# A change to a kernel

A Trainium2 kernel in Tile for eight cores. Each change is traced through the code before it is run; then its result is given, and at the end why.

## The inputs

From the reference program:

~~~python
kernel_name = 'mk_adaln_d1_jaxref_r4_e992a8'
~~~

The reference program's inputs, by name, type and shape, before any split over the cores:

~~~text
L0_attn_x: bfloat16 [2, 2048, 256]
L0_attn_Wq: bfloat16 [256, 256]
L0_attn_bq: bfloat16 [256]
L0_attn_Wk: bfloat16 [256, 256]
L0_attn_bk: bfloat16 [256]
L0_attn_Wv: bfloat16 [256, 256]
L0_attn_bv: bfloat16 [256]
L0_attn_Wo: bfloat16 [256, 256]
L0_attn_bo: bfloat16 [256]
L0_ffn_norm_gamma: bfloat16 [256]
L0_ffn_slot_norm_gamma: bfloat16 [256]
L0_ffn_slot_embeds: bfloat16 [8, 128, 256]
L0_ffn_w1: bfloat16 [8, 256, 1024]
L0_ffn_b1: bfloat16 [8, 1024]
L0_ffn_w2: bfloat16 [8, 1024, 256]
L0_ffn_b2: bfloat16 [8, 256]
L0_c: bfloat16 [2, 256]
L0_wmod: bfloat16 [256, 1536]
~~~

## The kernel

This version passes the check below. Parts that the changes do not touch are left out, as marked.

~~~python
import concourse.bass as bass
import concourse.tile as tile
from concourse import mybir
F32 = mybir.dt.float32
BF = mybir.dt.bfloat16
F16 = mybir.dt.float16
ALU = mybir.AluOpType
ACT = mybir.ActivationFunctionType
AX = mybir.AxisListType
GROUPS = [list(range(8))]
U = 307
UP = 308
# ... lines 13 to 31 left out
def kernel(tc, ins, outs):
    nc = tc.nc
    V, S, G, T, SP = nc.vector, nc.scalar, nc.gpsimd, nc.tensor, nc.sync
    x, out = ins["L0_attn_x"], outs[0]
    def dump(name, ap):
        if name in DBG:
            d = nc.dram_tensor(name, list(ap.shape), ap.dtype)
            SP.dma_start(out=d[tuple(slice(None) for _ in ap.shape)], in_=ap)
    pid = SP.partition_id()
    import contextlib
# ... lines 42 to 53 stand in the diff
        for i, n in enumerate(("L0_attn_Wq", "L0_attn_Wk", "L0_attn_Wv")):
# ... lines 55 to 64 stand in the diff
        SP.dma_start(out=gn_r[:, 0, :], in_=ins["L0_ffn_norm_gamma"][:].unsqueeze(0))
        SP.dma_start(out=gn_r[:, 1, :], in_=ins["L0_ffn_slot_norm_gamma"][:].unsqueeze(0))
        gcol = cst.tile([128, 2], BF, name="gcol")
        SP.dma_start(out=gcol[:], in_=ins["L0_ffn_norm_gamma"][:].rearrange("(c p) -> p c", p=128))
        Wo = cst.tile([128, 4, 256], BF, name="Wo")
        G.memset(Wo[:], 0.0)
# ... lines 71 to 78 stand in the diff
        SP.dma_start(out=w2[:], in_=ins["L0_ffn_w2"][0].rearrange("(c p) m -> p c m", p=128))
        b1c = cst.tile([128, 8], BF, name="b1c")
        SP.dma_start(out=b1c[:], in_=ins["L0_ffn_b1"][0].rearrange("(c p) -> p c", p=128))
        b2r = cst.tile([1, 256], BF, name="b2r")
        SP.dma_start(out=b2r[:], in_=ins["L0_ffn_b2"][0].unsqueeze(0))
        xs = cst.tile([128, 4, 256], BF, name="xs")
        SP.dma_start(out=xs[:], in_=x[0, bass.ds((pid % 4) * 512, 512), :].rearrange("(t p) d -> p t d", p=128))
        ident_f = cst.tile([128, 128], F32, name="ident_f")
        G.memset(ident_f[:], 1.0)
        G.affine_select(out=ident_f[:], in_=ident_f[:], compare_op=ALU.is_equal, fill=0.0, base=0,
                        pattern=[[-1, 128]], channel_multiplier=1)
        ident = cst.tile([128, 128], BF, name="ident")
        G.tensor_copy(ident[:], ident_f[:])
        ident_h = cst.tile([128, 128], F16, name="ident_h")
        G.tensor_copy(ident_h[:], ident_f[:])
        tri = cst.tile([128, 128], BF, name="tri")
        G.memset(tri[:], 1.0)
        G.affine_select(out=tri[:], in_=tri[:], compare_op=ALU.is_gt, fill=0.0, base=0,
                        pattern=[[1, 128]], channel_multiplier=-1)
        ones_b = cst.tile([128, 128], BF, name="ones_b")
        G.memset(ones_b[:], 1.0)
        ones_f = cst.tile([128, 128], F32, name="ones_f")
        G.memset(ones_f[:], 1.0)
        mean_f = cst.tile([128, 128], F32, name="mean_f")
        G.memset(mean_f[:], 1.0 / 256.0)
        hm = cst.tile([128, 4], F32, name="hm")
        G.memset(hm[:], 1.0)
        G.affine_select(out=hm[:], in_=hm[:], compare_op=ALU.is_ge, fill=0.0, base=0,
                        pattern=[[-32, 4]], channel_multiplier=1)
        G.affine_select(out=hm[:], in_=hm[:], compare_op=ALU.is_ge, fill=0.0, base=31,
                        pattern=[[32, 4]], channel_multiplier=-1)
        blk = cst.tile([128, 4, 32], BF, name="blk")
        G.tensor_copy(blk[:], hm[:].unsqueeze(2).broadcast_to([128, 4, 32]))
        hm32 = cst.tile([128, 4], F32, name="hm32")
        G.tensor_scalar(hm32[:], hm[:], 1.0 / 32.0, None, ALU.mult)
        pidx = cst.tile([128, 1], F32, name="pidx")
        G.iota(pidx[:], pattern=[[0, 1]], base=0, channel_multiplier=1, allow_small_or_imprecise_dtypes=True)
        hst = cst.tile([128, 4], F32, name="hst")
        G.iota(hst[:], pattern=[[32, 4]], base=0, channel_multiplier=0, allow_small_or_imprecise_dtypes=True)
        iof = cst.tile([128, UP], F32, name="iof")
        G.iota(iof[:], pattern=[[1, UP]], base=0, channel_multiplier=0, allow_small_or_imprecise_dtypes=True)
# ... lines 120 to 136 stand in the diff
        gam = cst.tile([128, 2, 256], F32, name="gam")
        G.memset(Qp[:, :, :, 48:64], 0.0)
# ... lines 139 to 150 stand in the diff
            for i in range(2):
                S.activation(sc[:, i:i + 1], cT[:, i:i + 1], ACT.Copy, scale=sg[:, i:i + 1])
# ... lines 153 to 181 stand in the diff
            va = pa.tile([128, 16], F32, name="va")
            vd = pa.tile([128, 16], F32, name="vd")
            rstd = pa.tile([128, 16], F32, name="rstd")
            rq = pa.tile([128, 16], F32, name="rq")
            V.tensor_tensor(va[:], st[:, :, 2], st[:, :, 5], ALU.add)
            V.tensor_tensor(vd[:], st[:, :, 1], st[:, :, 4], ALU.subtract)
            V.scalar_tensor_tensor(vd[:], vd[:], 0.25, vd[:], ALU.mult, ALU.mult)
            V.scalar_tensor_tensor(va[:], va[:], 1.0 / 256.0, vd[:], ALU.mult, ALU.add)
            S.activation(va[:], va[:], ACT.Sqrt, bias=eps[:])
            V.reciprocal(rstd[:], va[:])
            V.tensor_scalar(rq[:], rstd[:], 0.25, None, ALU.mult)
# ... lines 193 to 206 stand in the diff
            G.memset(Kp[:, :, :, :, 48:64], 0.0)
# ... lines 208 to 214 stand in the diff
                pq = ps.tile([128, 2, 2, 256], F32, name="pq", tag="pq", bufs=2)
                pqs[c] = pq
                for a_ in range(2):
                    for i in range(2):
                        t = 8 * a_ + 2 * c + i
                        ts = slice(128 * t, 128 * t + 128)
                        for dc in range(2):
                            T.matmul(pq[:, a_, i, 0:192], lhsT=XT[:, dc, ts], rhs=whi[:, dc, :], start=(dc == 0), stop=False)
                            T.matmul(pq[:, a_, i, 0:128], lhsT=XT[:, dc, ts], rhs=wlo[:, dc, :], start=False, stop=(dc == 1))
            def finish_(c):
                pq = pqs[c]
                tc2 = slice(2 * c, 2 * c + 2)
                sh = [128, 2, 2, 64]
                rb = rstd[:].rearrange("p (a t) -> p a t", a=2)[:, :, tc2].unsqueeze(3).broadcast_to(sh)
                rqb = rq[:].rearrange("p (a t) -> p a t", a=2)[:, :, tc2].unsqueeze(3).broadcast_to(sh)
                qc, kc = q32[:, :, tc2, :], k32[:, 0:2, tc2, :]
                V.tensor_tensor(kc, pq[:, :, :, 64:128], rb, ALU.mult)
                V.tensor_tensor(qc, pq[:, :, :, 0:64], rqb, ALU.mult)
                for a_ in range(2):
                    for i in range(2):
                        t = 8 * a_ + 2 * c + i
                        S.activation(Vt[:, t, :, 0:16], pq[:, a_, i, 128:192].rearrange("p (h d) -> p h d", h=4), ACT.Copy,
# ... lines 237 to 243 stand in the diff
                    S.copy(d4[:, :, :, 0:16], s4)
# ... lines 245 to 251 stand in the diff
                        for a_ in range(n):
                            for i in range(2):
                                j = 2 * (n * pr + a_) + i
# ... lines 255 to 266 stand in the diff
                    T.matmul(px_[:, dc, :], lhsT=X[:, t, 128 * dc:128 * dc + 128], rhs=r3[:, t, :], start=(t == 0), stop=(t == 15))
            xb = pa.tile([128, 2], F32, name="xb")
            xbb = pa.tile([128, 2, 2], F32, name="xbb")
            V.tensor_copy(xbb[:], px_[:])
            V.tensor_tensor(xb[:], xbb[:, :, 0], xbb[:, :, 1], ALU.add)
            xhl = pa.tile([128, 2, 2], BF, name="xhl")
            V.tensor_scalar(xb[:], xb[:], 1.0 / 2048.0, None, ALU.mult)
            V.tensor_copy(xhl[:, 0, :], xb[:])
            V.tensor_tensor(xhl[:, 1, :], xb[:], xhl[:, 0, :], ALU.subtract)
            pkb = ps.tile([128, 64], F32, name="pkb", tag="small", bufs=2)
            n = 0
            for hl in range(2):
                for dc in range(2):
                    T.matmul(pkb[:], lhsT=xhl[:, hl, dc:dc + 1].broadcast_to([128, 128]), rhs=whi[:, dc, 64:128],
                             start=(n == 0), stop=False)
                    T.matmul(pkb[:], lhsT=xhl[:, hl, dc:dc + 1].broadcast_to([128, 128]), rhs=wlo[:, dc, 64:128],
                             start=False, stop=(n == 3))
# ... lines 284 to 289 stand in the diff
            pb = ps.tile([128, 128], F32, name="pb", tag="small", bufs=2)
            for j, o in enumerate((0, 128)):
                n = 0
                for hl in range(2):
                    for dc in range(2):
                        T.matmul(pb[:, 64 * j:64 * j + 64], lhsT=sahl[:, hl, dc:dc + 1].broadcast_to([128, 128]),
                                 rhs=Wraw[:, dc, o:o + 64], start=(n == 0), stop=False)
                        n += 1
                T.matmul(pb[:, 64 * j:64 * j + 64], lhsT=ones_b[0:1, :], rhs=brow[:, 64 * j:64 * j + 64],
                         start=False, stop=True)
            biasq = pa.tile([128, 64], F32, name="biasq")
            V.tensor_scalar(biasq[:], pb[:, 0:64], 0.25, None, ALU.mult)
            V.tensor_copy(biasv[:], pb[:, 64:128])
            finish_(0)
            proj(2)
            finish_(1)
            turn_(0)
            proj(3)
            finish_(2)
            turn_(1)
# ... lines 310 to 320 stand in the diff
        bo_g = cst.tile([1, 256], BF, name="bo_g")
        gcf = cst.tile([128, 2], F32, name="gcf")
        m4 = cst.tile([128, 4], F32, name="m4")
        m4b = cst.tile([128, 4, 32], F32, name="m4b")
        with tc.sbuf_pool(name="pb_", bufs=2) as pbp, tc.psum_pool(name="psb", bufs=2) as ps:
            def spread(g):
# ... lines 327 to 329 left out
                if g < 3:
                    cs = slice(128 * t0, 128 * (t0 + n))
                    for h in range(4):
                        SP.dma_start(out=mrow[h, cs].rearrange("(t p) -> p t", p=128), in_=MxG[g][:, h, :])
                    for h in range(4):
                        SP.dma_start(out=Rs[32 * h:32 * h + 32, cs], in_=mrow[h:h + 1, cs].broadcast_to([32, 128 * n]))
                mv = MxG[g][:].rearrange("p h t -> p t h")
                ng = pbp.tile([128, n, 4], F32, name="ng", tag=f"ng{n}")
                G.tensor_scalar(ng[:], mv, -1.0, None, ALU.mult)
                G.tensor_copy(Qp[:, t0:t0 + n, :, 48], ng[:])
                G.tensor_tensor(Qp[:, t0:t0 + n, :, 49], ng[:], Qp[:, t0:t0 + n, :, 48], ALU.subtract)
# ... lines 341 to 349 stand in the diff
                    for hh in range(2):
                        h = 2 * pr + hh
                        rows = slice(64 * hh, 64 * hh + 64)
# ... lines 353 to 363 stand in the diff
                        V.tensor_tensor_reduce(out=jk[:], in0=pbt[:], in1=rl[:], scale=1.0, scalar=-3.0e38,
                                               op0=ALU.add, op1=ALU.max, accum_out=MxG[t // 5][:, h, t % 5:t % 5 + 1])
# ... lines 366 to 381 stand in the diff
        NA = 1088
        ND = 2048 - NA
        with tc.sbuf_pool(name="pc_", bufs=1) as pcp, tc.psum_pool(name="psc", bufs=1) as ps:
            pm4 = ps.tile([128, 2, 128], F32, name="pm4", tag="pm4")
            T.matmul(pm4[:, 0, :], lhsT=m4b[:].rearrange("p h i -> p (h i)"), rhs=ident_f[:], start=True, stop=True)
            Mb = pcp.tile([128, 4, 32], F32, name="Mb")
            V.tensor_copy(Mb[:], MxG[3][:].broadcast_to([128, 4, 32]))
            T.matmul(pm4[:, 1, :], lhsT=Mb[:].rearrange("p h i -> p (h i)"), rhs=ident_f[:], start=True, stop=True)
            S.copy(Rs[:, 1920:2048], pm4[:, 1, :])
# ... lines 391 to 394 left out
            V.tensor_scalar(lo[:], hi[:], -1.0 / 32.0, -1e-20, ALU.mult, ALU.add)
            V.tensor_scalar(stp[:], hi[:], lo[:], 1.0 / 32.0, ALU.subtract, ALU.mult)
# ... lines 397 to 399 left out
            V.scalar_tensor_tensor(th[:], jcol[:], stp[:], lo[:], ALU.mult, ALU.add)
            for it in range(NPASS):
                ca = pcp.tile([128, 1], F32, name="ca", tag="ca", bufs=2)
                S.activation(jnk2[:], Rs[:, ND:2048], ACT.Sign, scale=-1.0, bias=th[:], accum_out=ca[:])
                cnt = pcp.tile([128, 1], F32, name="cnt", tag="cnt", bufs=2)
                V.tensor_scalar(jnk[:], Rs[:, 0:ND], th[:], 0.0, ALU.is_ge, ALU.add, accum_out=cnt[:])
# ... lines 406 to 414 left out
                if it < NPASS - 1:
                    th = pcp.tile([128, 1], F32, name="th", tag="th", bufs=2)
                    V.scalar_tensor_tensor(th[:], pn[:], stp[:], pre[:], ALU.mult, ALU.add)
                lo2 = pcp.tile([128, 1], F32, name="lo2", tag="lo2", bufs=2)
                V.scalar_tensor_tensor(lo2[:], pn[:], stp[:], lo[:], ALU.mult, ALU.add)
# ... lines 420 to 422 left out
            V.tensor_scalar(lo4[:], hm32[:], lo[:], None, ALU.mult)
            pth = ps.tile([128, 4], F32, name="pth", tag="pn", bufs=2)
            T.matmul(pth[:], lhsT=ones_f[:], rhs=lo4[:], start=True, stop=True)
            sel = pcp.tile([128, 4, 16], BF, name="sel")
            V.tensor_tensor(sel[:], Mx[:], pth[:].unsqueeze(2).broadcast_to([128, 4, 16]), ALU.is_ge)
            cum = pcp.tile([128, 4, 17], BF, name="cum")
            V.memset(cum[:, :, 0:1], 0.0)
            for h in range(4):
                V.tensor_tensor_scan(cum[:, h, 1:17], ones_f[:, 0:16], sel[:, h, :], 0.0, ALU.mult, ALU.add)
            pr_ = ps.tile([128, 64], F32, name="pr_", tag="pn", bufs=2)
            T.matmul(pr_[:], lhsT=tri[:], rhs=sel[:].rearrange("p h t -> p (h t)"), start=True, stop=False)
            T.matmul(pr_[:], lhsT=ones_b[:], rhs=cum[:, :, 0:16], start=False, stop=True)
            selb = pcp.tile([128, 64], F32, name="selb")
            V.tensor_scalar(selb[:], sel[:].rearrange("p h t -> p (h t)"), -BIG, BIG - 1024.0, ALU.mult, ALU.add)
# ... lines 437 to 447 stand in the diff
                        T.matmul(pm[:], lhsT=shl[:, hl, kc:kc + 1].broadcast_to([128, 128]),
                                 rhs=wmod[:, kc, 512 + 512 * half:1024 + 512 * half], start=(n == 0), stop=(n == 3))
                        n += 1
                o = 256 * half
                S.activation(ga_[:], pm[:, o:o + 256], ACT.Abs)
                S.copy(gr[:], pm[:, o:o + 256])
                if half == 0:
                    S.copy(modb[:, 256:512], pm[:, 256:512])
                else:
                    S.activation(modb[:, 512:768], pm[:, 0:256], ACT.Copy, bias=1.0)
                G.tensor_scalar(ga_[:], ga_[:], 0.25, None, ALU.max)
# ... lines 459 to 561 stand in the diff
                pt = ps.tile([128, 1024], BF, name="pt", tag="tr", bufs=2)
# ... lines 563 to 568 stand in the diff
                cc.remote_dma_broadcast_einops(rcv[:], aT[:], remote_sem=sem, rearrange="R p (S f) -> S p R f", sizes={"S": 8})
                cc.wait_inc(sem, 16, acquire=[rcv[:]])
            b4 = (pidT // 4) * 4
            st = pcp.tile([128, 4, 6], F32, name="st")
            mv_ = pcp.tile([128, 4, 2], F32, name="mv_")
            rs4 = pcp.tile([128, 4], F32, name="rs4")
# ... lines 575 to 579 left out
            for tp in range(2):
                tp2 = slice(2 * tp, 2 * tp + 2)
                for tt in (2 * tp, 2 * tp + 1):
                    py = ps.tile([128, 256], F32, name="py", tag="py", bufs=2)
                    T.matmul(py[:], lhsT=ones_b[0:1, :], rhs=bo_g[:], start=True, stop=False)
                    T.matmul(py[:], lhsT=ident[:], rhs=xs[:, tt, :], start=False, stop=False)
# ... lines 586 to 588 left out
                    V.bn_stats(st[:, tt, :], py[:])
                    S.copy(x1[:, tt, :], py[:])
                    V.bn_aggr(mv_[:, tt, :], st[:, tt, :])
                S.activation(rs4[:, tp2], mv_[:, tp2, 1], ACT.Sqrt, bias=eps[:])
                V.reciprocal(rs4[:, tp2], rs4[:, tp2])
                for tt in (2 * tp, 2 * tp + 1):
                    V.scalar_tensor_tensor(ha[:, tt, :], x1[:, tt, :], mv_[:, tt, 0:1], modb[:, 512:768], ALU.subtract, ALU.mult)
                    V.scalar_tensor_tensor(hh_[:, tt, :], ha[:, tt, :], rs4[:, tt:tt + 1], modb[:, 256:512], ALU.mult, ALU.add)
                    sj = pcp.tile([128, 256], BF, name="sj", tag="sj", bufs=2)
                    S.activation(sj[:], hh_[:, tt, :], ACT.Square, accum_out=sq[:, tt:tt + 1])
                S.activation(sq[:, tp2], sq[:, tp2], ACT.Sqrt)
                V.tensor_scalar(sq[:, tp2], sq[:, tp2], 1e-12, None, ALU.max)
                V.reciprocal(sq[:, tp2], sq[:, tp2])
                pt = ps.tile([128, 1024], BF, name="pt", tag="tr", bufs=2)
                for tt in (2 * tp, 2 * tp + 1):
                    if tt % 2:
                        S.activation(xn[:, tt, :], hh_[:, tt, :], ACT.Copy, scale=sq[:, tt:tt + 1])
                    else:
                        V.tensor_scalar(xn[:, tt, :], hh_[:, tt, :], sq[:, tt:tt + 1], None, ALU.mult)
                    for dc in range(2):
                        T.transpose(pt[:, 256 * dc + 128 * (tt % 2):256 * dc + 128 * (tt % 2) + 128],
# ... lines 610 to 616 stand in the diff
            def slots(e):
                px = ps.tile([128, 256], F32, name="px", tag="py" if e < 6 else "pl", bufs=2)
                for tt in range(4):
                    T.matmul(px[:], lhsT=E2[:, e, tt, :], rhs=xn[:, tt, :], start=(tt == 0), stop=(tt == 3))
                S.copy(msg[:, e, 0:256], px[:])
            def turn(ep):
                pt = ps.tile([128, 1024], BF, name="pt", tag="tr", bufs=2)
                for i in range(2):
                    for tt in range(4):
                        T.transpose(pt[:, 512 * i + 128 * tt:512 * i + 128 * tt + 128],
                                    E2T[:, 2 * ep + i, 128 * tt:128 * tt + 128], ident[:])
                V.tensor_copy(E2[:, 2 * ep:2 * ep + 2].rearrange("p e t n -> p (e t n)"), pt[:])
            for ep in range(4):
                pl = ps.tile([128, 2, 512], F32, name="pl", tag="pl", bufs=2)
                for i in range(2):
                    e = 2 * ep + i
                    for dc in range(2):
                        T.matmul(pl[:, i, :], lhsT=snT[:, dc, 128 * e:128 * e + 128], rhs=xnT[:, dc, :],
                                 start=(dc == 0), stop=(dc == 1))
                    V.tensor_reduce(cm[:, e:e + 1], pl[:, i, :], AX.X, ALU.max, negate=True)
                    S.activation(E2T[:, e, :], pl[:, i, :], ACT.Exp, bias=cm[:, e:e + 1], accum_out=sme[:, e:e + 1])
# ... lines 638 to 651 left out
            with tc.collective(replica_groups=GROUPS, shared_outs=[rc2[:]], sems=1) as cc:
                (sem,) = cc.sems
                cc.remote_dma_broadcast_einops(rc2[:], msg[:], remote_sem=sem, rearrange="R p S f -> S p R f")
                cc.wait_inc(sem, 16, acquire=[rc2[:]])
            rm = pcp.tile([128, 4], F32, name="rm")
            def combine(tt):
# ... lines 658 to 665 left out
                pt = ps.tile([128, 1024], BF, name="pt", tag="tr", bufs=2)
# ... lines 667 to 714 left out
            with tc.collective(replica_groups=GROUPS, shared_outs=[eoA[:]], sems=1) as cc:
                (sem,) = cc.sems
                cc.remote_dma_broadcast_einops(eoA[:], eoS[:], remote_sem=sem, rearrange="R p S f -> S p R f")
                cc.wait_inc(sem, 16, acquire=[eoA[:]])
# ... lines 719 to 722 left out
            with tc.collective(replica_groups=GROUPS, shared_outs=[y[:] for y in yA], sems=4) as cc:
                for tt in range(4):
# ... lines 725 to 732 left out
                    cc.remote_dma_broadcast_einops(yA[tt][:], yo[:], remote_sem=cc.sems[tt], repeat="R p f -> S p R f")
# ... lines 734 to 737 left out
~~~

## The check

Each version is built for the chip and then run in the instruction-level simulator with its race detector on. The run must end, and the outputs must be finite and agree with the reference within bounds. A version can fail by a data race, a semaphore race, a deadlock, NaN or inf, wrong values, a read of memory that it has not written, or a refusal by the build. The simulator fills memory that was never written with NaN and refuses most reads of bytes that still belong to an earlier tile. Tile gives a tile its slot at its first write; tiles of one tag take their slots in the order in which the code first writes them, while other ready work may be reordered; a deadlock over slots is found when the kernel is built. The race detector takes semaphore waits and drains, with what follows from them, as order. Queue order serves between TensorE's matmuls and transposes, except in the row-tile case below; on another engine it does not order a compute instruction's write after an earlier compute instruction's read, whatever the distance. It also counts as data races, when nothing orders them, two engines on one PSUM bank and 32-partition quadrant, reads included; two matmuls from different row tiles of one tiling mode into one bank and quadrant; and two Pool instructions in which different Q7 cores both read or both write the same 16 partitions, the cores being counted from each operand's start partition. A wait on an engine's compute instruction covers its earlier compute instructions. Most reads of SBUF or PSUM bytes last written under another tensor's name are refused, padding included.

## Change 1, to the kernel above

~~~diff
--- before.py
+++ after.py
@@ -42,12 +42,14 @@
     es = contextlib.ExitStack()
     with es:
         cst = es.enter_context(tc.sbuf_pool(name="cst", bufs=1))
+        bcs = contextlib.ExitStack()
+        bc = bcs.enter_context(tc.sbuf_pool(name="bc", bufs=1))
         cT = cst.tile([128, 2], BF, name="cT")
         SP.dma_start(out=cT[:], in_=ins["L0_c"][0].rearrange("(c p) -> p c", p=128))
         wmod = cst.tile([128, 2, 1536], BF, name="wmod")
         wmv = ins["L0_wmod"][:, :].rearrange("(c p) m -> p c m", p=128)
         S.dma_start(out=wmod[:, :, 0:512], in_=wmv[:, :, 0:512])
-        X = cst.tile([128, 16, 256], BF, name="X")
+        X = bc.tile([128, 16, 256], BF, name="X")
         xv = x[0].rearrange("(t p) d -> p t d", p=128)
         SP.dma_start(out=X[:, 0:4, :], in_=xv[:, 0:4, :])
         Wraw = cst.tile([128, 2, 192], BF, name="Wraw")
@@ -55,10 +57,12 @@
             S.dma_start(out=Wraw[:, :, 64 * i:64 * i + 64], in_=ins[n][:, :].rearrange("(c p) m -> p c m", p=128))
         for i in range(1, 4):
             SP.dma_start(out=X[:, 4 * i:4 * i + 4, :], in_=xv[:, 4 * i:4 * i + 4, :])
-        SP.dma_start(out=wmod[:, :, 512:1536], in_=wmv[:, :, 512:1536])
+        slot = cst.tile([128, 8, 256], BF, name="slot")
+        SP.dma_start(out=slot[:], in_=ins["L0_ffn_slot_embeds"][:, :, :].rearrange("e s d -> s e d"))
         brow = cst.tile([1, 128], BF, name="brow")
         SP.dma_start(out=brow[:, 0:64], in_=ins["L0_attn_bq"][:].unsqueeze(0))
         SP.dma_start(out=brow[:, 64:128], in_=ins["L0_attn_bv"][:].unsqueeze(0))
+        SP.dma_start(out=wmod[:, :, 512:1536], in_=wmv[:, :, 512:1536])
         bo_r = cst.tile([1, 256], BF, name="bo_r")
         SP.dma_start(out=bo_r[:], in_=ins["L0_attn_bo"][:].unsqueeze(0))
         gn_r = cst.tile([1, 2, 256], BF, name="gn_r")
@@ -71,8 +75,6 @@
         wov = ins["L0_attn_Wo"][:, :].rearrange("(s h d) m -> h d s m", h=4, d=16)
         for h in range(4):
             SP.dma_start(out=Wo[32 * h:32 * h + 16, :, :], in_=wov[h])
-        slot = cst.tile([128, 8, 256], BF, name="slot")
-        SP.dma_start(out=slot[:], in_=ins["L0_ffn_slot_embeds"][:, :, :].rearrange("e s d -> s e d"))
         w1 = cst.tile([128, 2, 1024], BF, name="w1")
         SP.dma_start(out=w1[:], in_=ins["L0_ffn_w1"][0].rearrange("(c p) m -> p c m", p=128))
         w2 = cst.tile([128, 8, 256], BF, name="w2")
@@ -120,17 +122,19 @@
         io = cst.tile([128, UP], F16, name="io")
         G.tensor_scalar(io[:], iof[:], -1024.0, None, ALU.add)
         eps = cst.tile([128, 1], F32, name="eps")
-        G.memset(eps[:], 1e-5)
+        V.memset(eps[:], 1e-5)
         jst = cst.tile([128, 4], F32, name="jst")
         V.tensor_tensor(jst[:], hm[:], hst[:], ALU.mult)
         jcol = cst.tile([128, 1], F32, name="jcol")
         V.tensor_reduce(jcol[:], jst[:], AX.X, ALU.add)
         V.tensor_tensor(jcol[:], pidx[:], jcol[:], ALU.subtract)
         V.tensor_scalar(jcol[:], jcol[:], 1.0, None, ALU.add)
-        Qp = cst.tile([128, 16, 4, 64], BF, name="Qp")
-        QT = cst.tile([128, 2, 2048], BF, name="QT")
-        KT = cst.tile([128, 2, 3072], BF, name="KT")
-        Vt = cst.tile([128, 16, 4, 32], BF, name="Vt")
+        Qp = bc.tile([128, 16, 4, 64], BF, name="Qp")
+        QZ = bc.tile([128, 4, 2048], BF, name="QZ")
+        G.memset(QZ[64:128, 0:3:2, :], 0.0)
+        G.memset(QZ[0:64, 1:4:2, :], 0.0)
+        KT = bc.tile([128, 2, 3072], BF, name="KT")
+        Vt = bc.tile([128, 16, 4, 32], BF, name="Vt")
         Mx = cst.tile([128, 4, 16], F32, name="Mx")
         MxG = [cst.tile([128, 4, 5 if g < 3 else 1], F32, name=f"MxG{g}") for g in range(4)]
         modb = cst.tile([128, 1024], F32, name="modb")
@@ -139,12 +143,14 @@
         G.memset(Vt[:, :, :, 17:32], 0.0)
         G.memset(Vt[:, :, :, 16:17], 1.0)
         msg = cst.tile([128, 8, 264], BF, name="msg")
+        V.memset(msg[:, :, 261:264], 0.0)
+        ss8 = cst.tile([128, 8], F32, name="ss8")
         shl = cst.tile([128, 2, 2], BF, name="shl")
         biasv = cst.tile([128, 64], F32, name="biasv")
         with tc.sbuf_pool(name="pa", bufs=1) as pa, tc.psum_pool(name="psa", bufs=1) as ps:
             c2 = pa.tile([128, 2], F32, name="c2")
             S.activation(c2[:], cT[:], ACT.Tanh, scale=0.5)
-            S.activation(msg[:, :, 261:262], hm[:, 0:1].unsqueeze(1).broadcast_to([128, 8, 1]), ACT.Sqrt)
+            S.activation(msg[:, 0, 261:262], eps[:], ACT.Sqrt)
             sg = pa.tile([128, 2], F32, name="sg")
             S.activation(sg[:], c2[:], ACT.Copy, scale=0.5, bias=0.5)
             sc = pa.tile([128, 2], F32, name="sc")
@@ -153,29 +159,38 @@
             S.copy(shl[:, 0, :], sc[:])
             for i in range(2):
                 S.activation(shl[:, 1, i:i + 1], shl[:, 0, i:i + 1], ACT.Identity, scale=-1.0, bias=sc[:, i:i + 1])
-            pc = ps.tile([128, 4], F32, name="pc", tag="small", bufs=2)
-            for i, off in enumerate((0, 128, 256, 384)):
-                n = 0
-                for hl in range(2):
-                    for kc in range(2):
-                        T.matmul(pc[:, i:i + 1], lhsT=wmod[:, kc, off:off + 128], rhs=shl[:, hl, kc:kc + 1],
-                                 start=(n == 0), stop=(n == 3))
-                        n += 1
-            cols = pa.tile([128, 4], F32, name="cols")
-            S.activation(cols[:, 2:4], pc[:, 2:4], ACT.Copy, bias=1.0)
-            S.copy(cols[:, 0:2], pc[:, 0:2])
-            W1 = pa.tile([128, 2, 192], F32, name="W1")
-            for dc in range(2):
-                S.activation(W1[:, dc, :], Wraw[:, dc, :], ACT.Copy, scale=cols[:, 2 + dc:3 + dc])
-            pw = ps.tile([128, 192], F32, name="pw", tag="small", bufs=2)
-            for dc in range(2):
-                T.matmul(pw[:], lhsT=mean_f[:], rhs=W1[:, dc, :], start=(dc == 0), stop=(dc == 1))
-            W2 = pa.tile([128, 2, 192], F32, name="W2")
-            V.tensor_tensor(W2[:], W1[:], pw[:].unsqueeze(1).broadcast_to([128, 2, 192]), ALU.subtract)
-            whi = pa.tile([128, 2, 192], BF, name="whi")
-            S.copy(whi[:], W2[:])
-            wlo = pa.tile([128, 2, 128], BF, name="wlo")
-            V.tensor_tensor(wlo[:], W2[:, :, 0:128], whi[:, :, 0:128], ALU.subtract)
+            with tc.high_priority():
+                pc = ps.tile([128, 4], F32, name="pc", tag="small", bufs=2)
+                for i, off in enumerate((0, 128, 256, 384)):
+                    n = 0
+                    for hl in range(2):
+                        for kc in range(2):
+                            T.matmul(pc[:, i:i + 1], lhsT=wmod[:, kc, off:off + 128], rhs=shl[:, hl, kc:kc + 1],
+                                     start=(n == 0), stop=(n == 3))
+                            n += 1
+                cols = pa.tile([128, 4], F32, name="cols")
+                S.activation(cols[:, 2:4], pc[:, 2:4], ACT.Copy, bias=1.0)
+                S.copy(cols[:, 0:2], pc[:, 0:2])
+                W1 = pa.tile([128, 2, 192], F32, name="W1")
+                for dc in range(2):
+                    S.activation(W1[:, dc, :], Wraw[:, dc, :], ACT.Copy, scale=cols[:, 2 + dc:3 + dc])
+                pw = ps.tile([128, 192], F32, name="pw", tag="small", bufs=2)
+                for dc in range(2):
+                    T.matmul(pw[:], lhsT=mean_f[:], rhs=W1[:, dc, :], start=(dc == 0), stop=(dc == 1))
+                W2 = pa.tile([128, 2, 192], F32, name="W2")
+                V.tensor_tensor(W2[:], W1[:], pw[:].unsqueeze(1).broadcast_to([128, 2, 192]), ALU.subtract)
+                whi = pa.tile([128, 2, 192], BF, name="whi")
+                S.copy(whi[:], W2[:])
+                wlo = pa.tile([128, 2, 128], BF, name="wlo")
+                V.tensor_tensor(wlo[:], W2[:, :, 0:128], whi[:, :, 0:128], ALU.subtract)
+            XT = pa.tile([128, 2, 2048], BF, name="XT")
+            for t4 in range(4):
+                pt = ps.tile([128, 1024], BF, name="pt", tag="tr", bufs=2)
+                for dc in range(2):
+                    for i in range(4):
+                        T.transpose(pt[:, 512 * dc + 128 * i:512 * dc + 128 * i + 128],
+                                    X[:, 4 * t4 + i, 128 * dc:128 * dc + 128], ident[:])
+                S.copy(XT[:, :, 512 * t4:512 * t4 + 512], pt[:].rearrange("p (c n) -> p c n", c=2))
             st = pa.tile([128, 16, 6], F32, name="st")
             for t in range(16):
                 V.bn_stats(st[:, t, :], X[:, t, :])
@@ -193,14 +208,6 @@
             r3 = pa.tile([128, 16, 2], BF, name="r3")
             V.tensor_copy(r3[:, :, 0], rstd[:])
             V.tensor_tensor(r3[:, :, 1], rstd[:], r3[:, :, 0], ALU.subtract)
-            XT = pa.tile([128, 2, 2048], BF, name="XT")
-            for t4 in range(4):
-                pt = ps.tile([128, 1024], BF, name="pt", tag="tr", bufs=2)
-                for dc in range(2):
-                    for i in range(4):
-                        T.transpose(pt[:, 512 * dc + 128 * i:512 * dc + 128 * i + 128],
-                                    X[:, 4 * t4 + i, 128 * dc:128 * dc + 128], ident[:])
-                S.copy(XT[:, :, 512 * t4:512 * t4 + 512], pt[:].rearrange("p (c n) -> p c n", c=2))
             q32 = pa.tile([128, 2, 8, 64], F32, name="q32")
             k32 = pa.tile([128, 3, 8, 64], F32, name="k32")
             Kp = pa.tile([128, 3, 8, 4, 64], BF, name="Kp")
@@ -208,7 +215,7 @@
             G.memset(Kp[:, 0:2, :, :, 48:50], 1.0)
             Q5 = Qp[:].rearrange("p (a t) h d -> p a t h d", a=2)
             V5 = Vt[:].rearrange("p (a t) h d -> p a t h d", a=2)
-            QT5 = QT[:].rearrange("p r (a c n) -> p r a c n", a=2, c=4)
+            QZ5 = QZ[:].rearrange("p (r e) (a c n) -> p r e a c n", e=2, a=2, c=4)
             KT5 = KT[:].rearrange("p r (a c n) -> p r a c n", a=3, c=4)
             pqs = {}
             def proj(c):
@@ -237,7 +244,7 @@
                                      scale=rstd[:, t:t + 1])
                 G.tensor_tensor(kc, kc, kb[:].unsqueeze(1).unsqueeze(1).broadcast_to(sh), ALU.subtract)
                 G.tensor_tensor(k32[:, 2, tc2, :], k32[:, 1, tc2, :], k32[:, 0, tc2, :], ALU.subtract)
-                G.tensor_tensor(qc, qc, biasq[:].unsqueeze(1).unsqueeze(1).broadcast_to(sh), ALU.add)
+                V.tensor_tensor(qc, qc, biasq[:].unsqueeze(1).unsqueeze(1).broadcast_to(sh), ALU.add)
                 for src, dst, hi2, lo_ in ((k32, Kp[:], 16, 32), (q32, Q5, 32, 16)):
                     s4 = src[:, :, tc2, :].rearrange("p a t (h d) -> p a (t h) d", h=4)
                     d4 = dst[:, :, tc2, :, :].rearrange("p a t h d -> p a (t h) d")
@@ -245,7 +252,7 @@
                     V.tensor_tensor(d4[:, :, :, lo_:lo_ + 16], s4, d4[:, :, :, 0:16], ALU.subtract)
                     G.tensor_copy(d4[:, :, :, hi2:hi2 + 16], d4[:, :, :, 0:16])
             def turn_(c):
-                for src, dst, n, eng in ((Q5, QT5, 2, V), (Kp, KT5, 2, S), (Kp, KT5, 1, V)):
+                for src, dst, n in ((Q5, None, 2), (Kp, KT5, 2), (Kp, KT5, 1)):
                     pt = ps.tile([128, 1024], BF, name="pt", tag="tr", bufs=2)
                     o = 2 if n == 1 else 0
                     for pr in range(2):
@@ -255,12 +262,12 @@
                                 T.transpose(pt[:, 128 * j:128 * j + 128],
                                             src[:, o + a_, 2 * c + i, 2 * pr:2 * pr + 2, :].rearrange("p h d -> p (h d)"), ident[:])
                     pv = pt[:, 0:512 * n].rearrange("p (r a m) -> p r a m", r=2, a=n)
-                    if eng is V:
-                        V.tensor_copy(dst[:, :, o:o + n, c, :], pv)
+                    if dst is None:
+                        V.tensor_copy(QZ5[0:64, :, 0, :, c, :], pv[0:64])
+                        V.tensor_copy(QZ5[64:128, :, 1, :, c, :], pv[64:128])
                     else:
                         S.copy(dst[:, :, o:o + n, c, :], pv)
             proj(0)
-            proj(1)
             px_ = ps.tile([128, 2, 2], F32, name="px_", tag="small", bufs=2)
             for dc in range(2):
                 for t in range(16):
@@ -284,6 +291,7 @@
                     n += 1
             kb = pa.tile([128, 64], F32, name="kb")
             V.tensor_copy(kb[:], pkb[:])
+            proj(1)
             sahl = pa.tile([128, 2, 2], BF, name="sahl")
             V.tensor_copy(sahl[:, 0, :], cols[:, 0:2])
             V.tensor_tensor(sahl[:, 1, :], cols[:, 0:2], sahl[:, 0, :], ALU.subtract)
@@ -310,11 +318,23 @@
             finish_(3)
             turn_(2)
             turn_(3)
+            sst = pa.tile([128, 8, 6], F32, name="sst")
+            for e in range(8):
+                V.bn_stats(sst[:, e, :], slot[:, e, :])
+            sm2 = pa.tile([128, 8], F32, name="sm2")
+            G.tensor_tensor(ss8[:], sst[:, :, 1], sst[:, :, 1], ALU.mult)
+            G.tensor_tensor(sm2[:], sst[:, :, 4], sst[:, :, 4], ALU.mult)
+            G.tensor_tensor(ss8[:], ss8[:], sm2[:], ALU.add)
+            G.tensor_scalar(ss8[:], ss8[:], 128.0, None, ALU.mult)
+            G.tensor_tensor(ss8[:], ss8[:], sst[:, :, 2], ALU.add)
+            G.tensor_tensor(ss8[:], ss8[:], sst[:, :, 5], ALU.add)
+            S.activation(ss8[:], ss8[:], ACT.Sqrt)
+            V.tensor_scalar(ss8[:], ss8[:], 1e-12, None, ALU.max)
+            V.reciprocal(ss8[:], ss8[:])
             dump("dq", q32[:])
             dump("dk", k32[:])
-        Rs = cst.tile([128, 2048], F32, name="Rs")
+        Rs = bc.tile([128, 2048], F32, name="Rs")
         mrow = nc.dram_tensor("mrow", [4, 2048], F32)
-        ss8 = cst.tile([128, 8], F32, name="ss8")
         sn = cst.tile([128, 8, 256], BF, name="sn")
         snT = cst.tile([128, 2, 1024], BF, name="snT")
         Wg = cst.tile([128, 4, 256], BF, name="Wg")
@@ -341,9 +361,6 @@
                 if g == 2:
                     V.tensor_reduce(m4[:], Mx[:, :, 0:15], AX.X, ALU.max)
                     V.tensor_copy(m4b[:], m4[:].unsqueeze(2).broadcast_to([128, 4, 32]))
-            for e in range(8):
-                sj = pbp.tile([128, 256], BF, name="sj", tag="sj")
-                S.activation(sj[:], slot[:, e, :], ACT.Square, accum_out=ss8[:, e:e + 1])
             for t in range(16):
                 ts = slice(128 * t, 128 * t + 128)
                 for pr in range(2):
@@ -353,11 +370,11 @@
                         pd = ps.tile([128, 1024], F32, name="pd", tag="pd")
                         pbt = ps.tile([128, 1024], F32, name="pbt", tag="pbt")
                         for n in range(2):
-                            T.matmul(pd[:, 512 * n:512 * n + 512], lhsT=QT[rows, pr, ts],
-                                     rhs=KT[rows, pr, 2048 + 512 * n:2560 + 512 * n], start=True, stop=True)
+                            T.matmul(pd[:, 512 * n:512 * n + 512], lhsT=QZ[:, h, ts],
+                                     rhs=KT[:, pr, 2048 + 512 * n:2560 + 512 * n], start=True, stop=True)
                         for n in range(2):
-                            T.matmul(pbt[:, 512 * n:512 * n + 512], lhsT=QT[rows, pr, ts],
-                                     rhs=KT[rows, pr, 512 * n:512 * n + 512], start=True, stop=True)
+                            T.matmul(pbt[:, 512 * n:512 * n + 512], lhsT=QZ[:, h, ts],
+                                     rhs=KT[:, pr, 512 * n:512 * n + 512], start=True, stop=True)
                         rl = pbp.tile([128, 1024], F32, name="rl", tag="rl")
                         S.activation(rl[:], pd[:], ACT.Relu)
                         jk = pbp.tile([128, 1024], BF, name="jk", tag="jk")
@@ -366,16 +383,13 @@
                     if t % 5 == 0 and t > 0 and pr == 0:
                         spread(t // 5 - 1)
             spread(3)
-            S.activation(ss8[:], ss8[:], ACT.Sqrt)
-            V.tensor_scalar(ss8[:], ss8[:], 1e-12, None, ALU.max)
-            V.reciprocal(ss8[:], ss8[:])
         dump("dM", Mx[:])
         mids = contextlib.ExitStack()
         mid = mids.enter_context(tc.sbuf_pool(name="mid", bufs=1))
         pos = mid.tile([128, 64], F32, name="pos")
         posh = mid.tile([128, 64], F16, name="posh")
-        qsT = mid.tile([128, 4, UP], BF, name="qsT")
-        G.memset(qsT[:], 0.0)
+        qsT = mid.tile([128, 2, UP], BF, name="qsT")
+        prow = nc.dram_tensor("prow", [4, 2048], F16)
         oS = mid.tile([128, 3, 128], BF, name="oS")
         aT = cst.tile([128, 4096], BF, name="aT")
         PT = mid.tile([128, 3, 4, 2048], BF, name="PT")
@@ -437,11 +451,62 @@
             V.tensor_tensor(pos[:], selb[:], pr_[:], ALU.add)
             V.tensor_copy(posh[:], pos[:])
             dump("dpos", pos[:])
+            pg = ps.tile([128, 512], F32, name="pg", tag="pm")
+            T.matmul(pg[:], lhsT=ones_b[0:1, :], rhs=gn_r[:].rearrange("o a d -> o (a d)"), start=True, stop=True)
+            S.activation(gam[:].rearrange("p a d -> p (a d)"), pg[:], ACT.Copy, scale=16.0)
+            gg = cst.tile([128, 256], F32, name="gg")
+            G.tensor_tensor(gg[:], gam[:, 0, :], gam[:, 1, :], ALU.mult)
+            for e in range(8):
+                st_ = pcp.tile([128, 256], F32, name="st_", tag="st_", bufs=2)
+                G.tensor_scalar(st_[:], slot[:, e, :], ss8[:, e:e + 1], None, ALU.mult)
+                G.tensor_tensor(sn[:, e, :], st_[:], gg[:], ALU.mult)
+        with tc.sbuf_pool(name="pd_", bufs=1) as pcp, tc.psum_pool(name="psd", bufs=1) as ps:
+            posc = pcp.tile([128, 3], F32, name="posc")
+            for jc in range(3):
+                G.tensor_scalar(posc[:, jc:jc + 1], pidx[:], 128.0 * jc - 1024.0, None, ALU.add)
+            oT = pcp.tile([128, 384], F32, name="oT")
+            G.memset(oT[:, UP:384], 1.0)
+            Rhs = [pcp.tile([128, 2048], F16, name="Rh", tag="Rh", bufs=2) for h in range(4)]
+            for h in range(4):
+                SP.dma_start(out=prow[h].rearrange("(t p) -> p t", p=128), in_=posh[:, 16 * h:16 * h + 16])
+            for h in range(4):
+                SP.dma_start(out=Rhs[h][:], in_=prow[h:h + 1, :].broadcast_to([128, 2048]))
+            def gather(pr):
+                pqs = ps.tile([128, UP], F32, name="pqs", tag="pqs")
+                for t in range(16):
+                    for hh in range(2):
+                        h = 2 * pr + hh
+                        oh = pcp.tile([128, UP], BF, name="oh", tag="oh", bufs=12)
+                        (G if t % 5 == 4 else V).tensor_scalar(oh[:], io[:], pos[:, 16 * h + t:16 * h + t + 1], None, ALU.is_equal)
+                        T.matmul(pqs[64 * hh:64 * hh + 64, :], lhsT=Qp[:, t, h, :], rhs=oh[:], start=(t == 0), stop=(t == 15))
+                V.tensor_copy(qsT[:, pr, :], pqs[:])
+            def onehot(h):
+                for jc in range(3):
+                    V.tensor_scalar(PT[:, jc, h, :], Rhs[h][:], posc[:, jc:jc + 1], None, ALU.is_equal)
+            po = ps.tile([128, UP], F32, name="po", tag="po")
+            def attend(pr):
+                for kt in range(16):
+                    pss = ps.tile([128, 2, 512], F32, name="pss", tag="pss", bufs=3)
+                    for hh in range(2):
+                        rows = slice(64 * hh, 64 * hh + 64)
+                        T.matmul(pss[:, hh, 0:UP], lhsT=KT[rows, pr, 128 * kt:128 * kt + 128], rhs=qsT[rows, pr, :],
+                                 start=True, stop=True)
+                    pe = pcp.tile([128, 2, UP], BF, name="pe", tag="pe", bufs=3)
+                    S.activation(pe[:], pss[:, :, 0:UP], ACT.Exp)
+                    for hh in range(2):
+                        h = 2 * pr + hh
+                        T.matmul(po[32 * h:32 * h + 32, :], lhsT=Vt[:, kt, h, :], rhs=pe[:, hh, :],
+                                 start=(kt == 0), stop=(kt == 15))
+            gather(0)
+            attend(0)
+            gather(1)
+            onehot(0)
+            onehot(1)
             gs = pcp.tile([128, 256], F32, name="gs")
             ga_ = pcp.tile([128, 256], F32, name="ga_")
             gr = pcp.tile([128, 256], F32, name="gr")
             for half in range(2):
-                pm = ps.tile([128, 512], F32, name="pm", tag="pm")
+                pm = ps.tile([128, 512], F32, name="pm", tag="pqs")
                 n = 0
                 for hl in range(2):
                     for kc in range(2):
@@ -459,103 +524,39 @@
                 G.tensor_scalar(gs[:], gr[:], 0.0, 2.0, ALU.is_ge, ALU.mult)
                 G.tensor_scalar(gs[:], gs[:], -1.0, None, ALU.add)
                 G.tensor_tensor(modb[:, 768 * half:768 * half + 256], gs[:], ga_[:], ALU.mult)
-            pg = ps.tile([128, 512], F32, name="pg", tag="pm")
-            T.matmul(pg[:], lhsT=ones_b[0:1, :], rhs=gn_r[:].rearrange("o a d -> o (a d)"), start=True, stop=True)
-            S.activation(gam[:].rearrange("p a d -> p (a d)"), pg[:], ACT.Copy, scale=16.0)
             G.tensor_tensor(Wg[:], Wo[:], modb[:, 0:256].unsqueeze(1).broadcast_to([128, 4, 256]), ALU.mult)
             G.tensor_tensor(bo_g[:], bo_r[:], modb[0:1, 0:256], ALU.mult)
             G.tensor_scalar(gcf[:], gcol[:], 16.0, None, ALU.mult)
-            gg = cst.tile([128, 256], F32, name="gg")
-            G.tensor_tensor(gg[:], gam[:, 0, :], gam[:, 1, :], ALU.mult)
-        with tc.sbuf_pool(name="pd_", bufs=1) as pcp, tc.psum_pool(name="psd", bufs=1) as ps:
-            posc = pcp.tile([128, 3], F32, name="posc")
-            for jc in range(3):
-                G.tensor_scalar(posc[:, jc:jc + 1], pidx[:], 128.0 * jc - 1024.0, None, ALU.add)
-            oT = pcp.tile([128, 384], F32, name="oT")
-            G.memset(oT[:, UP:384], 1.0)
-            def gather(h):
-                pqs = ps.tile([128, UP], F32, name="pqs", tag="pqs")
-                for t in range(16):
-                    oh = pcp.tile([128, UP], BF, name="oh", tag="oh", bufs=6)
-                    V.tensor_scalar(oh[:], io[:], pos[:, 16 * h + t:16 * h + t + 1], None, ALU.is_equal)
-                    T.matmul(pqs[:], lhsT=Qp[:, t, 2 * (h // 2):2 * (h // 2) + 2, :].rearrange("p h d -> p (h d)"),
-                             rhs=oh[:], start=(t == 0), stop=(t == 15))
-                rows = slice(64 * (h % 2), 64 * (h % 2) + 64)
-                V.tensor_copy(qsT[rows, h, :], pqs[rows, :])
-            def onehot(h):
-                Rh = pcp.tile([128, 2048], F16, name="Rh", tag="Rh", bufs=2)
-                for n in range(4):
-                    R = ps.tile([128, 512], F32, name="R", tag="R", bufs=2)
-                    for j in range(4):
-                        c = 16 * h + 4 * n + j
-                        T.matmul(R[:, 128 * j:128 * j + 128], lhsT=posh[:, c:c + 1].broadcast_to([128, 128]),
-                                 rhs=ident_h[:], start=True, stop=True)
-                    if n % 2:
-                        S.copy(Rh[:, 512 * n:512 * n + 512], R[:])
-                    else:
-                        V.tensor_copy(Rh[:, 512 * n:512 * n + 512], R[:])
-                for jc in range(3):
-                    V.tensor_scalar(PT[:, jc, h, :], Rh[:], posc[:, jc:jc + 1], None, ALU.is_equal)
-            def attend(h):
-                po = ps.tile([128, UP], F32, name="po", tag="po")
-                for kq in range(8):
-                    pss = ps.tile([128, 2, 512], F32, name="pss", tag="pss", bufs=2)
-                    for i in range(2):
-                        kt = 2 * kq + i
-                        T.matmul(pss[:, i, 0:UP], lhsT=KT[:, h // 2, 128 * kt:128 * kt + 128], rhs=qsT[:, h, :],
-                                 start=True, stop=True)
-                    pe = pcp.tile([128, 2, UP], BF, name="pe", tag="pe", bufs=3)
-                    S.activation(pe[:], pss[:, :, 0:UP], ACT.Exp)
-                    for i in range(2):
-                        kt = 2 * kq + i
-                        T.matmul(po[:], lhsT=Vt[:, kt].rearrange("p h d -> p (h d)"), rhs=pe[:, i, :],
-                                 start=(kt == 0), stop=(kt == 15))
-                V.tensor_copy(oT[32 * h:32 * h + 32, 0:UP], po[32 * h:32 * h + 32, :])
-            gather(0)
-            for e in range(8):
-                st_ = pcp.tile([128, 256], F32, name="st_", tag="st_", bufs=2)
-                G.tensor_scalar(st_[:], slot[:, e, :], ss8[:, e:e + 1], None, ALU.mult)
-                G.tensor_tensor(sn[:, e, :], st_[:], gg[:], ALU.mult)
-            attend(0)
-            gather(1)
             attend(1)
-            gather(2)
-            onehot(0)
-            attend(2)
-            gather(3)
-            onehot(1)
             onehot(2)
             onehot(3)
-            attend(3)
-            rcp = pcp.tile([128, 3, 4], F32, name="rcp")
+            V.tensor_copy(oT[:, 0:UP], po[:])
+            ptr = ps.tile([128, 3, 128], F32, name="ptr", tag="pss", bufs=3)
             for jc in range(3):
-                ptr = ps.tile([128, 128], F32, name="ptr", tag="pss", bufs=2)
-                T.transpose(ptr[:], oT[:, 128 * jc:128 * jc + 128], ident_f[:])
-                v4 = ptr[:].rearrange("p (h d) -> p h d", h=4)
-                rc = pcp.tile([128, 4, 1], F32, name="rc", tag="rc", bufs=2)
-                V.tensor_scalar(rc[:], v4[:, :, 16:17], 1e-30, None, ALU.max)
-                V.reciprocal(rc[:], rc[:])
-                o4 = oS[:, jc, :].rearrange("p (h d) -> p h d", h=4)
-                V.tensor_tensor(o4, v4, rc[:].broadcast_to([128, 4, 32]), ALU.mult)
-                V.tensor_tensor(o4[:, :, 0:16], o4[:, :, 0:16], biasv[:].rearrange("p (h d) -> p h d", h=4), ALU.add)
+                T.transpose(ptr[:, jc, :], oT[:, 128 * jc:128 * jc + 128], ident_f[:])
+            v4 = ptr[:].rearrange("p j (h d) -> p (j h) d", h=4)
+            o4 = oS[:].rearrange("p j (h d) -> p (j h) d", h=4)
+            rc = pcp.tile([128, 12, 1], F32, name="rc")
+            V.tensor_scalar(rc[:], v4[:, :, 16:17], 1e-30, None, ALU.max)
+            V.reciprocal(rc[:], rc[:])
+            V.tensor_tensor(o4, v4, rc[:].broadcast_to([128, 12, 32]), ALU.mult)
+            o5 = oS[:].rearrange("p j (h d) -> p j h d", h=4)
+            for jc in range(3):
+                V.tensor_tensor(o5[:, jc, :, 0:16], o5[:, jc, :, 0:16], biasv[:].rearrange("p (h d) -> p h d", h=4), ALU.add)
             for n in range(4):
-                pa_ = ps.tile([128, 512], F32, name="pa_", tag="pss", bufs=2)
+                pa_ = ps.tile([128, 512], F32, name="pa_", tag="pss", bufs=3)
                 for jc in range(3):
                     for h in range(4):
                         T.matmul(pa_[32 * h:32 * h + 32, :], lhsT=oS[:, jc, 32 * h:32 * h + 32],
                                  rhs=PT[:, jc, h, 512 * n:512 * n + 512], start=(jc == 0), stop=(jc == 2))
                 if n == 0:
-                    S.activation(msg[:, :, 262:263], hm[:, 0:1].unsqueeze(1).broadcast_to([128, 8, 1]), ACT.Sqrt)
+                    S.activation(msg[:, 0, 262:263], eps[:], ACT.Sqrt)
                 S.copy(aT[:, 512 * n:512 * n + 512], pa_[:])
                 V.tensor_copy(aT[:, 2048 + 512 * n:2560 + 512 * n], pa_[:])
             dump("da", aT[:])
         mids.close()
-        E1T = cst.tile([128, 8, 512], BF, name="E1T")
-        x1 = cst.tile([128, 4, 256], F32, name="x1")
+        bcs.close()
         rcs = cst.tile([128, 4], F32, name="rcs")
-        rc2 = cst.tile([128, 8, 264], BF, name="rc2")
-        eoS = cst.tile([128, 8, 256], BF, name="eoS")
-        eoA = cst.tile([128, 8, 256], BF, name="eoA")
         pidT = T.partition_id()
         with tc.sbuf_pool(name="pf_", bufs=1) as pcp, tc.psum_pool(name="psf", bufs=1) as ps:
             for dc in range(2):
@@ -563,6 +564,11 @@
                 for e in range(8):
                     T.transpose(pt[:, 128 * e:128 * e + 128], sn[:, e, 128 * dc:128 * dc + 128], ident[:])
                 S.copy(snT[:, dc, :], pt[:])
+            E1T = pcp.tile([128, 8, 512], BF, name="E1T")
+            x1 = pcp.tile([128, 4, 256], F32, name="x1")
+            rc2 = pcp.tile([128, 8, 264], BF, name="rc2")
+            eoS = pcp.tile([128, 8, 256], BF, name="eoS")
+            eoA = pcp.tile([128, 8, 256], BF, name="eoA")
             rcv = pcp.tile([128, 8, 512], BF, name="rcv")
             with tc.collective(replica_groups=GROUPS, shared_outs=[rcv[:]], sems=1) as cc:
                 (sem,) = cc.sems
@@ -610,7 +616,6 @@
                                     xn[:, tt, 128 * dc:128 * dc + 128], ident[:])
                 V.tensor_copy(xnT[:, :, 256 * tp:256 * tp + 256], pt[:, 0:512].rearrange("p (c n) -> p c n", c=2))
             cm = pcp.tile([128, 8], F32, name="cm")
-            G.memset(msg[:, :, 263:264], 0.0)
             sme = pcp.tile([128, 8], F32, name="sme")
             E2T = pcp.tile([128, 8, 512], BF, name="E2T")
             E2 = pcp.tile([128, 8, 4, 128], BF, name="E2")
~~~

### Trace

1. The hunks, in order.
 - Pool `bc` opens after `cst`. X, Qp, QZ, KT, Vt and Rs live in it, and `bcs.close()` comes after `mids.close()`.
 - The `slot` and `wmod` loads are reordered on SP. `eps` is set by VectorE.
 - `QT` becomes `QZ [128,4,2048]`, with two Pool memsets, one starting at partition 64.
 - `msg[:, :, 261:264]` is zeroed early, and two Sqrt writes go to `msg[:,0,261]` and `msg[:,0,262]`.
 - The weight chain is under `high_priority`, the XT transposes move earlier, `proj(1)` moves later, and the bias add goes to VectorE.
 - `ss8` now comes from bn_stats in `pa`.
 - Scores use K=128 with QZ.
 - `qsT` is `[128,2,UP]`. `prow` is new in DRAM. `Rhs` has 4 tiles on 2 slots, and `oh` has 12 slots.
 - gather and attend work per head pair. `pss` has 3 buffers and `pm` uses tag `pqs`.
 - `sn` moves into `pc_`, and `gam` and `gg` move earlier within it. E1T, x1, rc2, eoS and eoA move into `pf_`.

2. Pool lifetimes. Does anything read a `bc` tile after the close? In the printed lines X is last read by `px_`, Rs in the `pc_` passes, Qp in `gather(1)`, and KT and Vt in `attend(1)`. All precede `bcs.close()`. The order of closing is mid, then bc, so the nesting holds. rc2 and eoA are collective outputs in reused memory; each is named in `shared_outs`, as `rcv` in the same pool is, and each is read after `wait_inc(..., acquire=...)`.

3. SBUF in the widest phase, `pd_`. cst is about 62 KB (wmod 6144, aT 8192, four of 4096 for slot, w1, w2 and modb, msg 4224, sn and snT 8192, and smaller tiles). bc is 8192+8192+16384+12288+4096+8192 = 57344. mid is 49152 for PT plus about 2.4 KB. pd_ has Rh 8192, oh 12×616 = 7392, pe 3696, oT 1536 and three of 1024, about 24 KB. The total is near 195,000 bytes against about 212,992. It fits with more than 5 KiB left.

4. PSUM in `pd_`. pss takes 2 banks × 3 = 6, pqs 1 and po 1, which makes 8. `pm` is 2048 bytes and fits pqs's bank; ptr (1536 bytes) and pa_ (2048) fit pss slots. In `pc_`, `pg` takes the `pm` tag that it had before. No overflow.

5. PSUM groups. In `gather`, t=0 and hh=0 writes partitions 0–63 with start, and hh=1 writes 64–127 with start. Does the second start clear the first group's bits? The Trainium skill's PSUM page makes the zero region bank × written quadrants, so quadrants 0–1 and 2–3 are independent. In `attend`, `po[32*h:32*h+32, :]` is one quadrant per head; head 2 starting in `attend(1)` clears quadrant 2 only. Then kt=15 closes each group, and `V.tensor_copy(oT[:, 0:UP], po[:])` reads four finished quadrants.

6. Row tiles. The matmuls with `KT[rows, pr, ...]` have K=64 at partitions 0 and 64. Do two row tiles meet in one bank? `pss[:, hh, 0:UP]` puts hh=0 in a slot's first bank and hh=1 in its second, and a row is 512 fp32, exactly 2 KiB. When a slot turns over, the same hh returns to the same bank. ptr and pa_ follow the Exp reads of the slot. No conflict.

7. QZ contents. `QZ5[0:64, :, 0, :, c, :]` has shape [64,2,2,256], as does `pv[0:64]`. Index r·2+e is the head; e=0 takes rows 0–63 and e=1 takes 64–127. The memsets zero rows 64–127 of heads 0 and 2 and rows 0–63 of heads 1 and 3. Every byte of QZ is written. KT is finite because Kp has columns 0–47 copied and 48–63 set. The K=128 product therefore equals the old K=64 one.

8. ss8. The `va` line uses fields 2 and 5 as sums of squared deviations, and 1 and 4 as means of 128 elements. The new sum, 128·(m1²+m4²) plus fields 2 and 5, is the sum of squares. The values agree with the removed Square accumulation.

9. Rhs and prow. Slots 0 and 1 take heads 0 and 1; the load of `Rhs[2]` waits for `onehot(0)`. Is a cycle possible? onehot(0) on VectorE needs Rhs[0], and gather(1) is only written ahead of it; gather needs pos, Qp and oh, none of which waits on the prow writes or the Rhs loads on SP. `Rhs[3]` waits for onehot(1) likewise. No cycle. The prow write and broadcast read have the same form as mrow. The posh values pass through F16 unchanged, as the matmul with the identity did.

10. oh and output shapes. Twelve slots serve VectorE and Pool writers; t=4, 9 and 14 go to Pool, six tiles per gather, and each is released by its own matmul. Pool reads `io` and `pos` in SBUF, which is legal. ptr viewed as [128,12,32] merges evenly (strides 128 and 32), matching oS. msg columns 261–263 are all written first by VectorE.

11. The order in `pa`. The "small" tag runs pc, pw, px_, pkb, pb, and each is evacuated before the third needs its slot. pq has two buffers: proj(0), proj(1), then finish_(0) before proj(2). The tr tag takes the four XT tiles first, then turn_. No cycle.

12. The Pool memsets. The lines are
 `G.tensor_scalar(io[:], iof[:], -1024.0, None, ALU.add)`, then
 `G.memset(QZ[64:128, 0:3:2, :], 0.0)`, `G.memset(QZ[0:64, 1:4:2, :], 0.0)`, then `G.memset(Qp[:, :, :, 48:64], 0.0)`.
 The check counts cores from the operand's start partition. For the first QZ memset core 0 writes partitions 64–79, core 1 80–95, core 2 96–111 and core 3 112–127. For io, and for the Qp memset, core 4 writes 64–79, core 5 80–95, and so on. So different cores write the same 16 partitions in neighbouring Pool instructions. Does disjoint memory excuse it? The rule names partitions, and it includes reads against reads, which is not a rule on shared bytes.

13. Is there a wait between them? io waits for iof, which covers iof and earlier, not io itself. QZ's memset touches a fresh tile in `bc`, with no earlier tile in its bytes, so no data dependency asks for a wait on io. The Qp memset is also a first write with no input. The Trainium skill's GPSIMD page says that core k starts instruction N+1 as soon as its share of N is done, with nothing synchronising the cores. Core 0 can be writing 64–79 for QZ while core 4 is at Qp's share of 64–79. Queue order therefore does not close it. Reordering by the scheduler would only change the neighbours: apart from the other QZ memset, the printed Pool writes around it, such as the Vt memsets, span 128 partitions from partition 0.

14. Other Pool operands added. The ss8 chain, `oh` and `posc` all start at partition 0, so core and partition agree. The memset from partition 64 is the only shifted Pool operand in the printed code.

15. Weighing. Values, space, PSUM, slots and lifetimes close. What remains is the shifted memset of `QZ[64:128, ...]` beside full-width Pool writes, with no dependency that would draw a wait. Unless the builder adds a wait of its own there, which the printed lines do not show, the race detector should report two Pool instructions on the same partitions. The forecast is a data race, with a pass as the alternative.

Verdict before the run: it fails with a data race (chance of passing: 44 in 100).

### Result

The version passed the check.

## Why change 1 passed

A near version was refused by the build:

~~~text
ValueError: Not enough space for pool "pf_" with 92.65625 kb per partition, max_allocated=0 in MemoryType.SB. There was 90.84375 kb per partition left
Pool allocated at kernel.py:558
~~~

From that version to this one:

~~~diff
--- before.py
+++ after.py
@@ -43,4 +43,6 @@
     with es:
         cst = es.enter_context(tc.sbuf_pool(name="cst", bufs=1))
+        bcs = contextlib.ExitStack()
+        bc = bcs.enter_context(tc.sbuf_pool(name="bc", bufs=1))
         cT = cst.tile([128, 2], BF, name="cT")
         SP.dma_start(out=cT[:], in_=ins["L0_c"][0].rearrange("(c p) -> p c", p=128))
@@ -48,5 +50,5 @@
         wmv = ins["L0_wmod"][:, :].rearrange("(c p) m -> p c m", p=128)
         S.dma_start(out=wmod[:, :, 0:512], in_=wmv[:, :, 0:512])
-        X = cst.tile([128, 16, 256], BF, name="X")
+        X = bc.tile([128, 16, 256], BF, name="X")
         xv = x[0].rearrange("(t p) d -> p t d", p=128)
         SP.dma_start(out=X[:, 0:4, :], in_=xv[:, 0:4, :])
@@ -128,10 +130,10 @@
         V.tensor_tensor(jcol[:], pidx[:], jcol[:], ALU.subtract)
         V.tensor_scalar(jcol[:], jcol[:], 1.0, None, ALU.add)
-        Qp = cst.tile([128, 16, 4, 64], BF, name="Qp")
-        QZ = cst.tile([128, 4, 2048], BF, name="QZ")
+        Qp = bc.tile([128, 16, 4, 64], BF, name="Qp")
+        QZ = bc.tile([128, 4, 2048], BF, name="QZ")
         G.memset(QZ[64:128, 0:3:2, :], 0.0)
         G.memset(QZ[0:64, 1:4:2, :], 0.0)
-        KT = cst.tile([128, 2, 3072], BF, name="KT")
-        Vt = cst.tile([128, 16, 4, 32], BF, name="Vt")
+        KT = bc.tile([128, 2, 3072], BF, name="KT")
+        Vt = bc.tile([128, 16, 4, 32], BF, name="Vt")
         Mx = cst.tile([128, 4, 16], F32, name="Mx")
         MxG = [cst.tile([128, 4, 5 if g < 3 else 1], F32, name=f"MxG{g}") for g in range(4)]
@@ -332,5 +334,5 @@
             dump("dq", q32[:])
             dump("dk", k32[:])
-        Rs = cst.tile([128, 2048], F32, name="Rs")
+        Rs = bc.tile([128, 2048], F32, name="Rs")
         mrow = nc.dram_tensor("mrow", [4, 2048], F32)
         sn = cst.tile([128, 8, 256], BF, name="sn")
@@ -554,4 +556,5 @@
             dump("da", aT[:])
         mids.close()
+        bcs.close()
         rcs = cst.tile([128, 4], F32, name="rcs")
         pidT = T.partition_id()
~~~

The place where the change could most easily have broken is the space for pool `pf_`, into which it moves `E1T`, `x1`, `rc2`, `eoS` and `eoA`. The line that keeps it right is `bcs.close()`, placed before `pf_` is opened.

In the near version X, Qp, QZ, KT, Vt and Rs were `cst` tiles, so they were still held when `pf_` opened. The message gives 92.65625 kb needed against 90.84375 kb left, a shortfall of 1.8125 kb.

In the passing version those six tiles lie in `bc`: 8192 + 8192 + 16384 + 12288 + 4096 + 8192 = 57344 bytes, 56 KiB per partition. Closing `bc` gives them back, so about 146.84 kb should be left for `pf_` (computed from the message, not printed by a run).

The close is safe for the data: in the printed lines the last readers of Rs, Qp, KT and Vt, which are the `pc_` passes, `gather(1)` and `attend(1)`, come before it, and X and QZ are last read earlier still. `bc` closes after `mids.close()`, so the nesting holds.

The deciding rule, that open pools must fit together, comes from the message.

The trace in hindsight. Steps 13 and 15 went wrong. `G.memset(QZ[64:128, 0:3:2, :], 0.0)` does put core 0 on partitions 64–79, as step 12 counts, and step 14 rightly finds no other shifted Pool operand in the printed code. Such writes race only where nothing orders them. Step 13 concluded from the missing data dependency that nothing does, and step 15 built the forecast on that. `QZ`, `io` and `Qp` are separate tiles, the other QZ memset covers `QZ[0:64, 1:4:2, :]`, and QZ's later writers are VectorE copies. Disjoint bytes alone do not explain the clean run, because the check's rule names partitions, as step 12 says. No message tells what kept the report away; a wait added by the builder, the exception that step 15 allowed, would fit the pass. The passing version holds that very line. On trn2 the hazard of two cores on the same 16 partitions is real, and the pass settles nothing there.

Step 3 recounts well, about 195,000 bytes, and `pd_` is the widest phase, but it left `pf_` unsummed. Step 2 treated `bcs.close()` only as a lifetime question and missed that the space depends on it.

To carry over. When tiles move into a late pool, add up that pool with everything still open at its entry. When a Pool operand starts off partition 0, count its cores against those of the neighbouring Pool instructions, and do not take the lack of a data dependency as proof that no wait stands between them.
